# A change to a kernel

A Trainium2 kernel in raw Bass. Each change is traced through the code before it is run; then its result is given, and at the end why.

## The inputs

From the reference program:

~~~python
kernel_name = 'mk_conv_attn_hybrid_d2_conv_nhwc512_r4_eaf68a'
~~~

The reference program's inputs, by name, type and shape:

~~~text
x: float32 [16, 16, 16, 128]
L0_conv_w_qkv: float32 [1536, 128]
L0_conv_pos_embedding: float32 [15, 15]
L0_conv_w_out: float32 [128, 512]
L0_conv_b_out: float32 [128]
L1_attn_w_qkv: float32 [128, 384]
L1_attn_b_qkv: float32 [384]
L1_attn_w_out: float32 [128, 128]
L1_attn_b_out: float32 [128]
L1_ffn_router_w: float32 [8, 128]
L1_ffn_router_b: float32 [8]
L1_ffn_fc1_w: float32 [8, 512, 128]
L1_ffn_fc1_b: float32 [8, 512]
L1_ffn_fc2_w: float32 [8, 128, 256]
L1_ffn_fc2_b: float32 [8, 128]
~~~

## The kernel

This version passes the check below. Parts that the changes do not touch are left out, as marked.

~~~python
import numpy as np
import concourse.bass as bass
from concourse import mybir
from contextlib import ExitStack
B, C = 16, 128
TOK = 256
NTOK = B * TOK
H0, D0 = 16, 32
NCH = H0 * D0 // 128
WIN = 64
NWIN = TOK // WIN
H1, D1 = 8, 16
PAD1 = 32
QK1 = 2 * C
PIECES = 3
HROWS = PIECES * D1
MROW = 2 * HROWS
NPAIR = H1 // 2
W1COLS = 3 * C
E, HID, TOPK = 8, 256, 2
NFC = E * HID // 128
TS = 256
NS = TS // 128
REGION = NTOK
NULL_ROW = E * REGION
NT = (TOPK * NTOK - E) // TS + E
ROW = C + 2
WT = 4 * 128 + 2 * C + 5
STG = 4
XB = 6
YB = 3
GRP = 512
NGRP = NTOK // GRP
MAXT = NTOK // TS
AU, BU = 4, 8
GU = 10
QUAD = 4
ST_LAG = 5
PTBUFS = 8
TB = 4
RBUFS = 4
GATHER_AWAKE = 32
SCALE0 = D0 ** -0.5
SCALE1 = C ** -0.5
EPS = 1e-5
C0_DMAS, C1_DMAS, F_DMAS = (2 + NCH) * 16, 13 * 16, 16
GN_FIRST = B // 4
class Image:
    def __init__(self, j, half, par):
        self.j, self.half, self.par = j, half, par
    def cols(self, width):
        return slice(self.j * width, (self.j + 1) * width)
def wait(eng, sem, value):
    if value <= 0:
        return
    eng.wait_ge(sem, value)
def chunk_use(n):
    return n + n // NCH
def value_use(pr):
    return (NCH + 1) * pr + NCH
def turned_head(J, prev, n):
    k = n - ST_LAG
    if k >= 0:
        return [] if J is None else [(J, k)]
    return [] if prev is None else [(prev, k + BU)]
def maxima(J, prev, n):
    if n == QUAD:
        return [] if J is None else [(J, 0)]
    return [(prev, 1)] if n == 0 and prev is not None else []
def four_heads(J, n):
    return [(J, {3: 0, 5: QUAD}[n])] if J is not None and n in (3, 5) else []
def turned(J, prev, n):
    if n % 2:
        return []
    u = n // 2 - 1
    return [(x, u % AU) for x in ((J if u >= 0 else prev),) if x is not None]
def applied(J, prev, n):
    return turned(J, prev, n - 1) if n % 2 else []
def collected(J, prev, n):
    if n % 2:
        return []
    return applied(J, prev, n - 1) if n else ([] if prev is None else [(prev, 2)])
def values_made(G, A, n):
    if n % NCH:
        return []
    return [(x, (n // NCH - 1) % 2) for x in ((G if n else A),) if x is not None]
def hybrid_kernel(nc, x_tok, x_ch, w0, wo0, bo0, pos, mask, ident_d, gmat_d, sel_d, iota_d,
                  w1, bq1, bk1, bv1, wo1, bo1, rw, rb, f1, f1b, f2, f2b, out):
    f32, f32r, bf16, u32 = mybir.dt.float32, mybir.dt.float32r, mybir.dt.bfloat16, mybir.dt.uint32
    ALU, ACT, AX = mybir.AluOpType, mybir.ActivationFunctionType, mybir.AxisListType
    ctx = ExitStack()
    with ctx:
        def sb(name, shape, dt=f32):
            return ctx.enter_context(nc.sbuf_tensor(name, shape, dt))
        def sem(name):
            return ctx.enter_context(nc.semaphore(name))
        def sem2(name):
            return [sem(f"{name}{p}") for p in range(2)]
# ... lines 99 to 151 left out
        with ExitStack() as first:
            def sf(name, shape):
                return first.enter_context(nc.sbuf_tensor(name, shape, f32))
# ... lines 155 to 162 left out
        def sa_(name, shape, dt=f32):
            return attention.enter_context(nc.sbuf_tensor(name, shape, dt))
# ... lines 165 to 189 left out
        v1 = sa_("v1", [128, 2, 2, H1, PAD1])
        pa = sa_("pa", [128, AU, 8, WIN])
        mxa = sa_("mxa", [128, 2, 8])
        sma = sa_("sma", [128, 2, 8])
        rca = sa_("rca", [128, 2, 8])
# ... lines 195 to 228 left out
        slots = nc.dram_tensor("slots", (NULL_ROW + TS, ROW), f32).ap()
        ysl = nc.dram_tensor("ysl", (TOPK * NTOK + NT * TS, C), f32).ap()
        def bank(name):
            return ctx.enter_context(nc.psum_tensor(name, [128, 512], f32))
# ... lines 233 to 247 left out
        g_mm, g_ev = sem("g_mm"), sem("g_ev")
        sa_mm, sa_add, sa_max, sa_sub, sa_exp, sa_sum, sa_rcp, sa_nrm = (
            sem(n) for n in ("sa_mm", "sa_add", "sa_max", "sa_sub", "sa_exp", "sa_sum", "sa_rcp", "sa_nrm"))
        ta_mm, ta_ev, oa_mm, oa_ev = (sem(n) for n in ("ta_mm", "ta_ev", "oa_mm", "oa_ev"))
        sb_mm, sb_max, mt_mm, mt_ev, st_mm, st_exp = (
# ... lines 253 to 288 left out
        LAGS = (2, 1, 0, -1, -2, -3, -4, -5, -6)
        def peeled(i):
            return [Image(i + lag, (i + lag) // 2, (i + lag) % 2) if 0 <= i + lag < B else None for lag in LAGS]
        def pipeline(iteration, after=None):
            for i in range(-2, B + 6):
                iteration(*peeled(i))
                if after is not None:
                    after(i)
        def rows_landed(eng):
            for b in range(YB):
                eng.wait_ge(y_dma[b], 16 * NS * ((NT - 1 - b) // YB + 1))
        def projection(J, use):
            return pM if J.j < 2 and use % 2 else pG
        def projection_read(J, use):
            return J.j * GU + use - (1 if J.j < 2 else 0)
        GN_PARTS = (range(0, GN_FIRST), range(GN_FIRST, B))
# ... lines 305 to 370 left out
            def after(i):
                if i == B:
                    sp.wait_ge(sa_mm, B * AU)
                    sp.wait_ge(oa_mm, B * AU)
                    sp.dma_start(fw[:, :, 0:4 * 128], f1.rearrange("p (e k) -> p e k", e=E)).then_inc(d_fw, 16)
                    sp.dma_start(fw[:, :, 4 * 128:4 * 128 + 2 * C], f2.rearrange("p (e k) -> p e k", e=E)).then_inc(d_fw, 16)
                    sp.dma_start(fw[:, :, WT - 5:WT - 1], f1b.rearrange("p (e k) -> p e k", e=E)).then_inc(d_fw, 16)
                    sp.dma_start(fw[:, :, WT - 1], f2b.rearrange("e c -> c e"), allow_slow_non_contiguous=True)\
                      .then_inc(d_fw, 16)
# ... lines 380 to 401 left out
        def _(pool):
# ... lines 403 to 407 left out
            def group_roots(part):
                t = slice(GN_PARTS[part].start, GN_PARTS[part].stop)
                pool.wait_ge(gn_eps, part + 1)
                pool.tensor_tensor(grs[:, t], gsq[:, t], half[:, t], ALU.pow).then_inc(gn_pow, 1)
                pool.wait_ge(gn_pow, part + 1)
            group_roots(0)
            def image(j):
                return Image(j, j // 2, j % 2)
# ... lines 416 to 428 left out
            def depart(K, n):
                for J, (s, k) in departures(K, n):
                    if (s, k) == (0, 0):
                        scatter_ready(J)
                    scatter(J, s, k)
            def scatter_ready(J):
                pool.wait_ge(r_two, J.j + 1)
                pool.wait_ge(z_slot[J.par], J.half * 16 + 16)
                pool.wait_ge(q_w2, J.j + 1)
                pool.wait_ge(q_slot, J.j + 1)
            def scatter(J, s, k):
                pool.indirect_dma_start(
                    slots, bass.IndirectOffsetOnAxis(ap=slot[:, J.j % RBUFS, k, s:s + 1], axis=0),
                    rec[:, J.j % RBUFS, s, k, :], None).then_inc(slot_dma[J.j % RBUFS], 16)
            def iteration(X, G, A, M, Bm, T, R, L, K):
# ... lines 444 to 474 left out
                for n in range(8):
# ... lines 476 to 503 left out
                    if A is not None and n % 2 == 0:
                        u = n // 2
                        pool.wait_ge(sa_max, A.j * AU + (u + 1))
                        pool.tensor_tensor(pa[:, u, :, :], pa[:, u, :, :],
                                           mxa[:, u % 2, :].unsqueeze(2).to_broadcast([128, 8, WIN]),
                                           ALU.subtract).then_inc(sa_sub, 1)
                    if A is not None and n % 2 == 1:
                        u = n // 2
                        b = u % 2
                        pool.wait_ge(sa_rcp, A.j * AU + (u + 1))
                        pool.tensor_tensor(pa[:, u, :, :], pa[:, u, :, :],
                                           rca[:, b, :].unsqueeze(2).to_broadcast([128, 8, WIN]),
                                           ALU.mult).then_inc(sa_nrm, 1)
# ... lines 517 to 550 left out
        def _(a):
# ... lines 552 to 558 left out
            def iteration(X, G, A, M, Bm, T, R, L, K):
                def keys_or_queries(n):
                    a.wait_ge(g_mm, G.j * GU + (chunk_use(n) + 1))
                    if n < NCH:
                        wait(a, sa_mm, (G.j - 1) * AU)
                        a.activation(k0[:, G.par, n, :], projection(G, chunk_use(n))[:, 0:TOK], ACT.Copy).then_inc(g_ev, 1)
                    else:
                        wait(a, sa_mm, (G.j - 1) * AU)
                        if G.j < 2:
                            a.wait_ge(c_dve, (WVL, W1L)[G.j])
                        a.activation(q0[:, G.par, n - NCH, :], projection(G, chunk_use(n))[:, 0:TOK], ACT.Copy,
                                     scale=SCALE0).then_inc(g_ev, 1)
                for n in range(8):
# ... lines 572 to 621 left out
                    if A is not None and n % 2 == 1:
                        u = n // 2
                        a.wait_ge(sa_sub, A.j * AU + (u + 1))
                        a.activation(pa[:, u, :, :], pa[:, u, :, :], ACT.Exp).then_inc(sa_exp, 1)
                    if G is not None and n % 2 == 1:
                        keys_or_queries(n)
# ... lines 628 to 647 left out
                    for J, u in turned(A, M, n):
                        wait(a, ta_mm, J.j * AU + (u + 1))
                        wait(a, oa_mm, J.j * AU + (u - 1))
                        a.activation(pta[:, u % 2, :], pTA[:, :], ACT.Copy).then_inc(ta_ev, 1)
                    for J, q in maxima(Bm, T, n):
                        a.wait_ge(mt_mm, J.j * 2 + q + 1)
                        a.activation(q1[MROW:MROW + QUAD, J.par, 2 * q:2 * q + 2, :],
                                     pTB[MROW:MROW + QUAD, 0:TOK].unsqueeze(1).to_broadcast([QUAD, 2, TOK]),
                                     ACT.Copy).then_inc(mt_ev, 1)
            def after(i):
                if i == -1:
                    a.wait_ge(d_c1, C1_DMAS)
                    a.activation(w1s[:, 0:C], w1s[:, 0:C], ACT.Copy, scale=SCALE1).then_inc(c_act, 1)
                    a.wait_ge(c_act, W1S)
                    a.activation(w1h[:, :], w1s, ACT.Copy).then_inc(c_act, 1)
                    a.activation(bq1x[:, :], bq1s[:, :], ACT.Copy, scale=SCALE1).then_inc(c_act, 1)
            pipeline(iteration, after)
            a.wait_ge(ob_mm, B * BU)
            a.wait_ge(r_f, B)
            a.wait_ge(m_v, B)
            a.wait_ge(d_fw, 64)
            a.wait_ge(t_dexp, 1)
            def weights(t):
                if t >= STG:
                    a.wait_ge(y_ev, t - STG + 1)
                e = a.value_load(t_exp[0:1, t:t + 1], min_val=0, max_val=E - 1)
                a.activation(ws[:, t % STG, :], fw[:, bass.ds(e, 1), :].rearrange("p a k -> p (a k)"), ACT.Copy)\
                 .then_inc(e_w, 1)
            def gate(t):
                a.wait_ge(e_w, t + 1)
                a.wait_ge(e_h1, t + 1)
                wait(a, e_gat, t - 1)
                for c in range(2):
                    last = a.activation(sil[:, t % 2, c, :], (pSA, pSB)[t % 2][:, c * TS:(c + 1) * TS], ACT.Silu,
                                        bias=ws[:, t % STG, WT - 5 + c:WT - 4 + c])
                last.then_inc(e_sil, 1)
            def evict(t):
                a.wait_ge(e_y, t + 1)
                wait(a, y_T, t - 1)
                a.activation(yt[:, t % 2, :], (pOB, pOA)[t % 2][:, 0:TS], ACT.Identity,
                             bias=ws[:, t % STG, WT - 1:WT]).then_inc(y_ev, 1)
            weights(0)
            weights(1)
            for t in range(NT + 1):
                if t < NT:
                    gate(t)
                if t > 0:
                    evict(t - 1)
                if t + 2 < NT:
                    weights(t + 2)
            rows_landed(a)
            for g in range(NGRP):
                a.dma_start(yc[:, 1, g, :].rearrange("p (s c) -> p s c", c=C), ysl_v[1, g]).then_inc(y_in[g // 2], 16)
        @block.vector
        def _(v):
            def statistics(images, part):
                for j in images:
                    if j % 4 == 0:
                        v.wait_ge(d_x[j // 4], 16)
                    last = v.bn_stats(gst[:, j, :], xch[:, j * TOK:(j + 1) * TOK])
                last.then_inc(gn_own, 1)
                v.wait_ge(gn_own, 5 * part - 4)
                for j in images:
                    last = v.bn_aggr(gmv[:, j, :], gst[:, j, :])
                last.then_inc(gn_own, 1)
                v.wait_ge(gn_own, 5 * part - 3)
                t = slice(images.start, images.stop)
                v.tensor_tensor(gsq[:, t], gmv[:, t, 0], gmv[:, t, 0], ALU.mult).then_inc(gn_own, 1)
                v.wait_ge(gn_own, 5 * part - 2)
                v.tensor_tensor(gmv[:, t, 1], gmv[:, t, 1], gsq[:, t], ALU.add).then_inc(gn_e2, 1)
            def group_variance(images, part):
                t = slice(images.start, images.stop)
                v.wait_ge(gn_mm, part)
                v.tensor_copy(gsum[:, t, :], pOB[:, 2 * t.start:2 * t.stop].rearrange("p (b t) -> p b t", t=2))\
                 .then_inc(gn_cp, 1)
                v.wait_ge(gn_cp, part)
                v.tensor_tensor(gsq[:, t], gsum[:, t, 0], gsum[:, t, 0], ALU.mult).then_inc(gn_own, 1)
                v.wait_ge(gn_own, 5 * part - 1)
                v.tensor_tensor(gsq[:, t], gsum[:, t, 1], gsq[:, t], ALU.subtract).then_inc(gn_own, 1)
                v.wait_ge(gn_own, 5 * part)
                v.tensor_scalar(gsq[:, t], gsq[:, t], EPS, None, ALU.add).then_inc(gn_eps, 1)
            statistics(GN_PARTS[0], 1)
            group_variance(GN_PARTS[0], 1)
            v.wait_ge(c_act, W0H)
            v.tensor_tensor(w0l[:, :], w0s, w0h[:, :].bitcast(f32), ALU.subtract).then_inc(c_dve, 1)
            v.wait_ge(c_act, WVH)
            v.tensor_tensor(wvl[:, :], wvs, wvh[:, :].bitcast(f32), ALU.subtract).then_inc(c_dve, 1)
            v.wait_ge(d_mask, 16)
            v.wait_ge(d_pos, 16 * 16)
            for pr in range(2):
                for ky in range(8):
                    last = v.tensor_tensor(bias0[:, pr, :, ky], posr[:, :, 7 - ky], masks[:, pr, :, ky], ALU.add)
            last.then_inc(c_dve, 1)
            statistics(GN_PARTS[1], 2)
            v.wait_ge(z_pool, 3)
            v.tensor_scalar(later[:, :], laterf[:, :], 0.0, None, ALU.is_gt).then_inc(z_later, 1)
            def iteration(X, G, A, M, Bm, T, R, L, K):
                for n in range(8):
                    if L is not None and n == 2:
                        if L.j == 0:
                            v.wait_ge(d_f, F_DMAS)
                            v.wait_ge(z_pool, 5)
                        v.wait_ge(r_lg, L.j + 1)
                        if K is not None:
                            v.wait_ge(q_pos, K.j + 1)
                        v.tensor_tensor(lg[:, :, :], pTA[:, 0:2 * E].rearrange("p (s e) -> p s e", s=2), rbs[:, :, :],
                                        ALU.add).then_inc(r_lgev, 1)
                    if L is not None and n == 4:
                        v.wait_ge(q_top, L.j * 3 + 1)
                        wait(v, q_exp, L.j)
                        v.tensor_tensor(rdel[:, :, :], mx8[:, :, 1:2], mx8[:, :, 0:1], ALU.subtract).then_inc(q_d, 1)
                        for s in range(2):
                            last = v.max_index(ix8[:, s, :], mx8[:, s, :], lg[:, s, :])
                        last.then_inc(q_top, 1)
                    if K is not None and n == 0:
                        v.wait_ge(q_both, K.j + 1)
                        wait(v, q_pos, K.j)
                        v.tensor_tensor(ahead[:, 0, :], ahead[:, 1, :], both[:, 1 - K.par, 1, :], ALU.add).then_inc(q_fin, 1)
                        v.wait_ge(q_fin, K.j * 3 + 1)
                        v.tensor_tensor(ahead[:, 1, :], ahead[:, 0, :], both[:, K.par, 0, :], ALU.add).then_inc(q_a1, 1)
                    if K is not None and n == 1:
                        v.wait_ge(q_den, K.j + 1)
                        v.wait_ge(r_two, K.j + 1)
                        v.reciprocal(rec[:, K.j % RBUFS, :, 0, C:C + 1], rden[:, :, :]).then_inc(q_fin, 1)
                    if K is not None and n == 2:
                        v.wait_ge(q_pos, K.j + 1)
                        wait(v, q_mine, K.j)
                        v.tensor_tensor(place[:, :, :], pTA[:, 2 * E:4 * E].rearrange("p (s e) -> p s e", s=2),
                                        ebase[:, :].unsqueeze(1).to_broadcast([128, 2, E]), ALU.add).then_inc(q_place, 1)
                    if L is not None and n == 3:
                        v.wait_ge(r_lgev, L.j + 1)
                    if L is not None and n == 3:
                        for s in range(2):
                            last = v.max(mx8[:, s, :], lg[:, s, :])
                        last.then_inc(q_top, 1)
                    if K is not None and n == 4:
                        v.wait_ge(q_mine, K.j + 1)
                        v.tensor_reduce(slotf[:, :, :], mine[:, :, :, :], AX.X, ALU.add).then_inc(q_fin, 1)
                    if K is not None and n == 5:
                        v.wait_ge(q_fin, K.j * 3 + 3)
                        wait(v, slot_dma[K.j % RBUFS], K.j // RBUFS * 64)
                        v.tensor_copy(slot[:, K.j % RBUFS, :, :], slotf[:, :, :]).then_inc(q_slot, 1)
                    if M is not None and n == 3:
                        v.wait_ge(m_o, M.j + 1)
                        v.wait_ge(m_xb, M.j + 1)
                        wait(v, m_tb, M.j)
                        v.tensor_tensor(t1[:, :, :], pM[:, 0:TOK].rearrange("p (s c) -> p s c", s=2),
                                        xt[:, M.par, :, :], ALU.add).then_inc(m_t, 1)
                        v.wait_ge(m_t, M.j + 1)
                        for s in range(2):
                            last = v.bn_stats(st1[:, s, :], t1[:, s, :])
                        last.then_inc(m_st, 1)
                    if R is not None and n == 2:
                        v.wait_ge(r_o, R.j + 1)
                        v.wait_ge(m_tb, R.j + 1)
                        wait(v, res_dma, R.j * 16)
                        v.tensor_tensor(t2[:, :, :], pOB[:, 0:TOK].rearrange("p (s c) -> p s c", s=2),
                                        t1b[:, R.j % TB, :, :], ALU.add).then_inc(r_t, 1)
                    if K is not None and n == 2:
                        v.wait_ge(q_fin, K.j * 3 + 2)
                        v.tensor_tensor(rec[:, K.j % RBUFS, :, 1, C:C + 1], rec[:, K.j % RBUFS, :, 0, C:C + 1], rexp[:, :, :],
                                        ALU.mult).then_inc(q_w2, 1)
                    if T is not None and n == 7:
                        heads = pOB[:, :].rearrange("p (s h e) -> p s h e", s=2, e=PAD1)
                        v.wait_ge(ot_mm, T.j + 1)
                        v.reciprocal(rco[:, :, :], heads[:, :, :, D1]).then_inc(ot_rcp, 1)
                        wait(v, on_mm, T.j)
                        v.wait_ge(ot_rcp, T.j + 1)
                        v.tensor_tensor(on1[:, :, :, :], heads[:, :, :, 0:D1],
                                        rco[:, :, :].unsqueeze(3).to_broadcast([128, 2, H1, D1]), ALU.mult).then_inc(ot_nrm, 1)
                    if M is not None and n == 3:
                        v.wait_ge(m_st, M.j + 1)
                    if Bm is not None:
                        bank = (pSB, pSA)[n % 2]
                        v.wait_ge(sb_mm, Bm.j * BU + (n + 1))
                        r = MROW + n // 2 % 2 * 2
                        if Bm.j == 0:
                            v.wait_ge(z_pool, 8)
                        v.tensor_reduce(mxb[:, Bm.par, n // QUAD, n % 2, r:r + 2],
                                        bank[:, :].rearrange("p (a k) -> p a k", a=2), AX.X,
                                        ALU.max, negate=True).then_inc(sb_max, 1)
                    if M is not None and n == 6:
                        v.wait_ge(m_qhi, M.j + 1)
                        v.scalar_tensor_tensor(kst1[:, 1, :], pM[:, 0:TOK], bk1s[:, 0:1], kst1[:, 0, :].bitcast(f32),
                                               ALU.add, ALU.subtract).then_inc(m_klo, 1)
                        v.scalar_tensor_tensor(qst1[:, 2, :], pM[:, TOK:2 * TOK], bq1x[:, 0:1], qst1[:, 0, :].bitcast(f32),
                                               ALU.add, ALU.subtract).then_inc(m_qlo, 1)
                    if M is not None and n == 3:
                        for s in range(2):
                            last = v.bn_aggr(mv1[:, s, :], st1[:, s, :])
                        last.then_inc(m_ag, 1)
                        v.wait_ge(m_ag, M.j + 1)
                        v.tensor_scalar(rs1[:, :], mv1[:, :, 1], EPS, None, ALU.add).then_inc(m_eps, 1)
                    if R is not None and n == 4:
                        wait(v, r_two, R.j - 1)
                        v.wait_ge(r_pow, R.j + 1)
                        for s in range(2):
                            last = v.tensor_scalar(tn2[:, R.par, s, :], t2[:, s, :],
                                                   mv2[:, s, 0:1], rs2[:, s:s + 1], ALU.subtract, ALU.mult)
                        last.then_inc(r_tn, 1)
                    if A is not None and n % 4 == 0:
                        if A.j == 0 and n == 0:
                            v.wait_ge(c_dve, BIAS)
                        for u, bank in ((n // 2, pSA), (n // 2 + 1, pOA)):
                            v.wait_ge(sa_mm, A.j * AU + (u + 1))
                            wait(v, ta_mm, (A.j - 1) * AU + (u + 1))
                            v.tensor_tensor(pa[:, u, :, :].rearrange("p (r c) k -> p r c k", r=2),
                                            bank[:, :].rearrange("p (r c k) -> p r c k", r=2, c=NCH),
                                            bias0[:, :, :, :].rearrange("p r x y -> p r (x y)").unsqueeze(2)
                                            .to_broadcast([128, 2, NCH, WIN]), ALU.add).then_inc(sa_add, 1)
                    if A is not None and n % 4 == 0:
                        u = n // 2
                        b = u % 2
                        v.wait_ge(sa_add, A.j * AU + (u + 1))
                        wait(v, sa_sub, A.j * AU + (u - 1))
                        v.tensor_reduce(mxa[:, b, :], pa[:, u, :, :], AX.X, ALU.max).then_inc(sa_max, 1)
                    if M is not None and n == 5:
                        v.wait_ge(m_hi, M.j + 1)
                        v.tensor_tensor(t1l[:, :], pM[:, 0:TOK], t1h[:, :].bitcast(f32),
                                        ALU.subtract).then_inc(m_lo, 1)
                    if A is not None and n % 2 == 1:
                        u = n // 2
                        b = u % 2
                        v.wait_ge(sa_exp, A.j * AU + (u + 1))
                        v.tensor_reduce(sma[:, b, :], pa[:, u, :, :], AX.X, ALU.add).then_inc(sa_sum, 1)
                    if R is not None and n == 2:
                        v.wait_ge(r_t, R.j + 1)
                        for s in range(2):
                            last = v.bn_stats(st2[:, s, :], t2[:, s, :])
                        last.then_inc(r_st, 1)
                        v.wait_ge(r_st, R.j + 1)
                    if A is not None and n % 2 == 1:
                        v.wait_ge(sa_sum, A.j * AU + (u + 1))
                        wait(v, sa_nrm, A.j * AU + (u - 1))
                        v.reciprocal(rca[:, b, :], sma[:, b, :]).then_inc(sa_rcp, 1)
                    if A is not None and n % 4 == 1:
                        u = n // 2 + 1
                        b = u % 2
                        v.wait_ge(sa_add, A.j * AU + (u + 1))
                        wait(v, sa_sub, A.j * AU + (u - 1))
                        v.tensor_reduce(mxa[:, b, :], pa[:, u, :, :], AX.X, ALU.max).then_inc(sa_max, 1)
                    if R is not None and n == 2:
                        for s in range(2):
                            last = v.bn_aggr(mv2[:, s, :], st2[:, s, :])
                        last.then_inc(r_ag, 1)
                    if R is not None and n == 2:
                        v.wait_ge(r_ag, R.j + 1)
                        v.tensor_scalar(rs2[:, :], mv2[:, :, 1], EPS, None, ALU.add).then_inc(r_eps, 1)
                    if M is not None and n == 3:
                        wait(v, m_T, M.j)
                        v.wait_ge(m_pow, M.j + 1)
                        for s in range(2):
                            last = v.tensor_scalar(tn1[:, s, :], t1[:, s, :],
                                                   mv1[:, s, 0:1], rs1[:, s:s + 1], ALU.subtract, ALU.mult)
                        last.then_inc(m_tn, 1)
                    if L is not None and n == 5:
                        v.wait_ge(q_top, L.j * 3 + 2)
                        if K is not None:
                            v.wait_ge(q_mine, K.j + 1)
                        v.tensor_tensor(chose[:, :, :, :], iota[:, :].unsqueeze(1).unsqueeze(1).to_broadcast([128, 2, 2, E]),
                                        ix8[:, :, 0:2].rearrange("p s k -> p k s").unsqueeze(3).to_broadcast([128, 2, 2, E]),
                                        ALU.is_equal).then_inc(q_top, 1)
                    if L is not None and n == 7:
                        v.wait_ge(q_exp, L.j + 1)
                        v.tensor_scalar(rden[:, :, :], rexp[:, :, :], 1.0, None, ALU.add).then_inc(q_den, 1)
            def after(i):
                if i == -1:
                    v.wait_ge(c_act, W1H)
                    v.tensor_tensor(w1l[:, :], w1s, w1h[:, :].bitcast(f32), ALU.subtract).then_inc(c_dve, 1)
                    group_variance(GN_PARTS[1], 2)
            pipeline(iteration, after)
            v.wait_ge(ob_mm, B * BU)
            v.wait_ge(q_a1, B)
            v.tensor_tensor(total[:, :], ahead[:, 1, :], both[:, (B - 1) % 2, 1, :], ALU.add).then_inc(t_tot, 1)
            v.wait_ge(z_pool, 6)
            v.tensor_scalar(upto[:, :, :], upto[:, :, :], 0.0, None, ALU.is_ge).then_inc(t_chain, 1)
            v.wait_ge(t_mm, 1)
            v.tensor_copy(cnt[:, :], pM[:, 0:E]).then_inc(t_cnt, 1)
            v.wait_ge(t_cnt, 1)
            v.tensor_tensor(over[:, :, :], cnt[:, :].unsqueeze(2).to_broadcast([128, E, MAXT]),
                            step_n[:, :].unsqueeze(1).to_broadcast([128, E, MAXT]), ALU.is_gt).then_inc(t_chain, 1)
            v.wait_ge(t_chain, 2)
            v.tensor_reduce(tiles_e[:, :], over[:, :, :], AX.X, ALU.add).then_inc(t_chain, 1)
            v.wait_ge(t_chain, 3)
            v.tensor_tensor(sums_e[:, :, :], tiles_e[:, :].unsqueeze(1).to_broadcast([128, E, E]), upto[:, :, :],
                            ALU.mult).then_inc(t_chain, 1)
            v.wait_ge(t_chain, 4)
            v.tensor_reduce(ends_e[:, :], sums_e[:, :, :], AX.X, ALU.add).then_inc(t_chain, 1)
            v.wait_ge(t_chain, 5)
            v.tensor_tensor(past[:, :, :], tile_n[:, :].unsqueeze(2).to_broadcast([128, NT, E]),
                            ends_e[:, :].unsqueeze(1).to_broadcast([128, NT, E]), ALU.is_ge).then_inc(t_chain, 1)
            v.wait_ge(t_chain, 6)
            v.tensor_reduce(of_e[:, :], past[:, :, :], AX.X, ALU.add).then_inc(t_chain, 1)
            v.tensor_tensor(pastn[:, :, :], past[:, :, :], tiles_e[:, :].unsqueeze(1).to_broadcast([128, NT, E]),
                            ALU.mult).then_inc(t_chain, 1)
            v.wait_ge(t_chain, 7)
            v.tensor_scalar(t_exp[:, :], of_e[:, :], float(E - 1), None, ALU.min).then_inc(t_dexp, 1)
            v.wait_ge(t_chain, 8)
            v.tensor_reduce(begun[:, :], pastn[:, :, :], AX.X, ALU.add).then_inc(t_chain, 1)
            v.wait_ge(t_chain, 9)
            v.tensor_tensor(within[:, :], tile_n[:, :], begun[:, :], ALU.subtract).then_inc(t_chain, 1)
            v.wait_ge(t_chain, 10)
            v.tensor_scalar(within[:, :], within[:, :], float(TS), None, ALU.mult).then_inc(t_chain, 1)
            v.wait_ge(t_chain, 11)
            v.scalar_tensor_tensor(first_row[:, :], of_e[:, :], float(REGION), within[:, :], ALU.mult, ALU.add)\
             .then_inc(t_chain, 1)
            v.wait_ge(t_chain, 12)
            v.tensor_scalar(t_row[:, :], first_row[:, :], float(NULL_ROW), None, ALU.min).then_inc(t_drow, 1)
            def use_of_tiles():
                v.tensor_tensor(own[:, :, :], iota[:, :].unsqueeze(1).to_broadcast([128, NT, E]),
                                of_e[:, :].unsqueeze(2).to_broadcast([128, NT, E]), ALU.is_equal).then_inc(t_chain, 1)
                v.wait_ge(t_chain, 13)
                v.tensor_tensor(ownn[:, :, :], own[:, :, :], cnt[:, :].unsqueeze(1).to_broadcast([128, NT, E]),
                                ALU.mult).then_inc(t_chain, 1)
                v.wait_ge(t_chain, 14)
                v.tensor_reduce(left[:, :], ownn[:, :, :], AX.X, ALU.add).then_inc(t_chain, 1)
                v.wait_ge(t_chain, 15)
                v.tensor_tensor(left[:, :], left[:, :], within[:, :], ALU.subtract).then_inc(t_chain, 1)
                v.wait_ge(t_chain, 16)
                v.tensor_tensor(valid[:, :, :], left[:, :].unsqueeze(2).to_broadcast([128, NT, NS]),
                                row_n[:, :].unsqueeze(1).to_broadcast([128, NT, NS]), ALU.is_gt).then_inc(t_chain, 1)
                v.wait_ge(t_chain, 17)
                v.tensor_tensor(unused[:, :, :], valid[:, :, :], spare[:, :, :],
                                ALU.mult).then_inc(t_chain, 1)
                v.wait_ge(t_chain, 18)
                v.tensor_tensor(unused[:, :, :], spare[:, :, :], unused[:, :, :],
                                ALU.subtract).then_inc(t_valid, 1)
            def tokens(t):
                v.wait_ge(e_xT, t + 1)
                wait(v, e_h2, t - 1)
                v.tensor_copy(xs[:, t % 2, :], pG[:, 0:TS]).then_inc(e_x, 1)
            def gated(t):
                v.wait_ge(e_h2, t + 1)
                v.wait_ge(e_sil, t + 1)
                wait(v, e_y, t - 1)
                for c in range(2):
                    last = v.scalar_tensor_tensor(act[:, t % 2, c, :], (pTA, pTB)[t % 2][:, c * TS:(c + 1) * TS],
                                                  ws[:, t % STG, WT - 3 + c:WT - 2 + c], sil[:, t % 2, c, :],
                                                  ALU.add, ALU.mult)
                last.then_inc(e_gat, 1)
            def rows_out(t):
                v.wait_ge(x_dma[t % XB], 16 * (t // XB + 1))
                wait(v, y_dma[t % YB], 16 * NS * (t // YB))
                wait(v, e_dst, 2 * t)
                v.tensor_tensor(dsf[:, :], xt2[:, t % XB, :, C + 1].bitcast(u32), valid[:, t, :], ALU.mult)\
                 .then_inc(e_dst, 1)
                v.wait_ge(e_dst, 2 * t + 1)
                v.tensor_tensor(dst[:, t % YB, :], dsf[:, :], unused[:, t, :], ALU.add).then_inc(e_dst, 1)
            def weighted(t):
                v.wait_ge(y_T, t + 1)
                v.tensor_tensor(yo[:, t % YB, :, :], pM[:, 0:TS].rearrange("p (s c) -> p s c", s=NS),
                                xt2[:, t % XB, :, C:C + 1].to_broadcast([128, NS, C]), ALU.mult).then_inc(y_w, 1)
            v.wait_ge(t_dexp, 1)
            tokens(0)
            use_of_tiles()
            v.wait_ge(t_valid, 1)
            for t in range(NT + 2):
                if t + 1 < NT:
                    tokens(t + 1)
                if 0 <= t - 2:
                    rows_out(t - 2)
                if t < NT:
                    gated(t)
                if 0 <= t - 2:
                    weighted(t - 2)
            for g in range(NGRP):
                if g == 0:
                    v.wait_ge(res_dma, 16 * B)
                v.wait_ge(y_in[g // 2], 64)
                v.tensor_tensor(yc[:, 0, g, :], yc[:, 0, g, :], res2[:, g * GRP:(g + 1) * GRP], ALU.add).then_inc(o_one, 1)
                if g % 2 == 1:
                    v.wait_ge(o_one, g + 1)
                    v.tensor_tensor(yc[:, 0, g, :], yc[:, 0, g, :], yc[:, 1, g, :], ALU.add).then_inc(o_odd, 1)
        @block.tensor
        def _(pe):
            def split_product(out_, wh, wl, xh, xl):
                pe.matmul(out_, wh, xh, start=True, stop=False)
                pe.matmul(out_, wl, xh, start=False, stop=False)
                return pe.matmul(out_, wh, xl, start=False, stop=True)
            def keep_awake(bank, count):
                for _ in range(count):
                    pe.matmul(bank[:, :], w0h[:, 0:128], w0h[:, 0:512], start=True, stop=True)
            def group_means(part):
                images = GN_PARTS[part]
                pe.wait_ge(gn_e2, part + 1)
                pe.matmul(pOB[:, 2 * images.start:2 * images.stop], gmat,
                          gmv[:, images.start:images.stop, :].rearrange("p b t -> p (b t)"),
                          start=True, stop=True).then_inc(gn_mm, 1)
            pe.wait_ge(d_gm, 16)
            group_means(0)
            def iteration(X, G, A, M, Bm, T, R, L, K):
                def keys_or_queries(n):
                    if n == 0:
                        if G.j == 0:
                            pe.wait_ge(c_act, W0H)
                            keep_awake(pSB, 6)
                        pe.wait_ge(x_l, G.j + 1)
                        if G.j == 0:
                            pe.wait_ge(c_dve, W0L)
                        if G.j == 1:
                            pe.wait_ge(gn_cp, 1)
                            group_means(1)
                    wait(pe, g_ev, projection_read(G, chunk_use(n)))
                    c = NCH + n if n < NCH else n - NCH
                    split_product(projection(G, chunk_use(n))[:, 0:TOK], w0h[:, c * 128:(c + 1) * 128], w0l[:, c * 128:(c + 1) * 128],
                                  xnh[:, G.par, :], xnl[:, G.par, :]).then_inc(g_mm, 1)
                for n in range(8):
                    if A is not None and M is not None and Bm is None:
                        keep_awake(pSB, 1)
                    if G is None and Bm is not None and M is not None:
                        if n > 0 or A is None:
                            pe.wait_ge(g_ev, B * GU)
                            keep_awake(pG, 2)
                    elif A is None and R is not None and (T is not None or n in (3, 5)):
                        keep_awake(pG, 4)
                    if Bm is not None:
                        if n % 2 == 0:
                            pe.wait_ge(kq_dma[Bm.par][n // 2], Bm.half * 48 + 48)
                        wait(pe, sb_max, Bm.j * BU + (n - 1))
                        if A is not None and n % 2 == 1:
                            pe.wait_ge(sa_add, A.j * AU + (n // 2 + 1))
                        if R is not None and n == 6:
                            pe.wait_ge(r_f, R.j + 1)
                        pe.matmul((pSB, pSA)[n % 2][:, :], q1[0:MROW, Bm.par, n // 2, n % 2 * 128:(n % 2 + 1) * 128],
                                  kbd1[Bm.par][0:MROW, n // 2, :, :].rearrange("p a k -> p (a k)"), start=True, stop=True)\
                          .then_inc(sb_mm, 1)
                    if R is not None and n == 5:
                        pe.wait_ge(r_tn, R.j + 1)
                        if Bm is not None:
                            pe.wait_ge(sb_max, Bm.j * BU + n)
                        for s in range(2):
                            mm = pe.transpose(pSB[:, s * 128:(s + 1) * 128], tn2[:, R.par, s, :], ident[:, :])
                        mm.then_inc(r_T, 1)
                    if A is not None and n % 4 == 0:
                        u = n // 2
                        if u == 0:
                            pe.wait_ge(g_ev, A.j * GU + (chunk_use(2 * NCH - 1) + 1))
                        wait(pe, sa_add, A.j * AU + u)
                        wait(pe, oa_ev, A.j * AU - 1 if u == 0 else A.j * AU + 1)
                        if Bm is not None:
                            wait(pe, sb_max, Bm.j * BU + n)
# ... lines 1089 to 1133 left out
                    for J, u in applied(A, M, n):
# ... lines 1135 to 1138 left out
                        if A is not None and n % 4 == 1:
                            pe.wait_ge(sa_add, A.j * AU + n // 2 + 2)
                        for w in range(NWIN):
                            for jj in range(2):
# ... lines 1143 to 1162 left out
                    for J, u in turned(A, M, n):
# ... lines 1164 to 1171 left out
                        for jj in range(4):
                            mm = pe.transpose(pTA[:, jj * 128:(jj + 1) * 128],
                                              pa[:, u, 2 * jj:2 * jj + 2, :].rearrange("p h k -> p (h k)"),
                                              ident[:, :])
                        mm.then_inc(ta_mm, 1)
# ... lines 1177 to 1242 left out
            def turn_tokens(t):
                pe.wait_ge(x_dma[t % XB], 16 * (t // XB + 1))
                wait(pe, e_x, t)
                for n in range(NS):
                    mm = pe.transpose(pG[:, n * 128:(n + 1) * 128], xt2[:, t % XB, n, 0:C], ident[:, :])
                mm.then_inc(e_xT, 1)
            def hidden(t, first_piece, bank, done):
                for c in range(2):
                    w = slice((first_piece + c) * 128, (first_piece + c + 1) * 128)
                    mm = pe.matmul(bank[:, c * TS:(c + 1) * TS], ws[:, t % STG, w], xs[:, t % 2, :],
                                   start=True, stop=True)
                mm.then_inc(done, 1)
            def projected(t):
                y = (pOB, pOA)[t % 2]
                pe.wait_ge(e_gat, t + 1)
                wait(pe, y_ev, t - 1)
                for c in range(2):
                    w = slice(4 * 128 + c * C, 4 * 128 + (c + 1) * C)
                    mm = pe.matmul(y[:, 0:TS], ws[:, t % STG, w], act[:, t % 2, c, :], start=(c == 0), stop=(c == 1))
                mm.then_inc(e_y, 1)
            def turn_rows(t):
                pe.wait_ge(y_ev, t + 1)
                if t == 0:
                    pe.wait_ge(t_cnt, 1)
                wait(pe, y_w, t)
                for n in range(NS):
                    mm = pe.transpose(pM[:, n * 128:(n + 1) * 128], yt[:, t % 2, n * 128:(n + 1) * 128], ident[:, :])
                mm.then_inc(y_T, 1)
# ... lines 1271 to 1287 left out
def kernel(x, L0_conv_w_qkv, L0_conv_pos_embedding, L0_conv_w_out, L0_conv_b_out, L1_attn_w_qkv, L1_attn_b_qkv,
# ... lines 1289 to 1292 left out
    def host(a):
        return np.asarray(a)
# ... lines 1295 to 1308 left out
    iota = np.tile(np.arange(E, dtype=np.float32), (128, 1))
    def padded(a):
        a = a.reshape((H1, D1) + a.shape[1:])
        return np.concatenate([a, np.zeros_like(a)], axis=1).reshape((H1 * PAD1,) + a.shape[2:])
    w1 = host(L1_attn_w_qkv)
    bq = host(L1_attn_b_qkv)
    def twice(a):
        a = a.reshape(a.shape[:-1] + (2, 1, 64))
        return np.concatenate([a, a], axis=-2).reshape(a.shape[:-3] + (QK1,))
# ... lines 1318 to 1344 left out
    args = [nc.dram_tensor(n, a.shape, mybir.dt.from_np(a.dtype), kind="ExternalInput").ap()
            for n, a in arrays.items()]
    out = nc.dram_tensor("out_dram", (NTOK, C), mybir.dt.float32, kind="ExternalOutput").ap()
# ... lines 1348 to 1352 left out
~~~

## The check

Each version is built for the chip and then run in the instruction-level simulator with its race detector on. The run must end, and the outputs must be finite and agree with the reference within bounds. A version can fail by a data race, a semaphore race, a deadlock, NaN or inf, wrong values, a read of memory that it has not written, or a refusal by the build. The simulator fills memory that was never written with NaN and refuses most reads of bytes that still belong to an earlier tile.

## Change 1, to the kernel above

~~~diff
--- before.py
+++ after.py
@@ -845,6 +845,12 @@
                             last = v.tensor_scalar(tn2[:, R.par, s, :], t2[:, s, :],
                                                    mv2[:, s, 0:1], rs2[:, s:s + 1], ALU.subtract, ALU.mult)
                         last.then_inc(r_tn, 1)
+                    if A is not None and n % 2 == 0:
+                        u = n // 2
+                        b = u % 2
+                        v.wait_ge(sa_add, A.j * AU + (u + 1))
+                        wait(v, sa_sub, A.j * AU + (u - 1))
+                        v.tensor_reduce(mxa[:, b, :], pa[:, u, :, :], AX.X, ALU.max).then_inc(sa_max, 1)
                     if A is not None and n % 4 == 0:
                         if A.j == 0 and n == 0:
                             v.wait_ge(c_dve, BIAS)
@@ -855,12 +861,6 @@
                                             bank[:, :].rearrange("p (r c k) -> p r c k", r=2, c=NCH),
                                             bias0[:, :, :, :].rearrange("p r x y -> p r (x y)").unsqueeze(2)
                                             .to_broadcast([128, 2, NCH, WIN]), ALU.add).then_inc(sa_add, 1)
-                    if A is not None and n % 4 == 0:
-                        u = n // 2
-                        b = u % 2
-                        v.wait_ge(sa_add, A.j * AU + (u + 1))
-                        wait(v, sa_sub, A.j * AU + (u - 1))
-                        v.tensor_reduce(mxa[:, b, :], pa[:, u, :, :], AX.X, ALU.max).then_inc(sa_max, 1)
                     if M is not None and n == 5:
                         v.wait_ge(m_hi, M.j + 1)
                         v.tensor_tensor(t1l[:, :], pM[:, 0:TOK], t1h[:, :].bitcast(f32),
@@ -880,12 +880,6 @@
                         v.wait_ge(sa_sum, A.j * AU + (u + 1))
                         wait(v, sa_nrm, A.j * AU + (u - 1))
                         v.reciprocal(rca[:, b, :], sma[:, b, :]).then_inc(sa_rcp, 1)
-                    if A is not None and n % 4 == 1:
-                        u = n // 2 + 1
-                        b = u % 2
-                        v.wait_ge(sa_add, A.j * AU + (u + 1))
-                        wait(v, sa_sub, A.j * AU + (u - 1))
-                        v.tensor_reduce(mxa[:, b, :], pa[:, u, :, :], AX.X, ALU.max).then_inc(sa_max, 1)
                     if R is not None and n == 2:
                         for s in range(2):
                             last = v.bn_aggr(mv2[:, s, :], st2[:, s, :])
~~~

### Trace

1. Hunks in order.
 - Hunk 1 adds a vector block on `n % 2 == 0`, with `u = n // 2` and `b = u % 2`. It waits on `sa_add` and `sa_sub`, reduces `pa[:, u]` into `mxa[:, b, :]`, and increments `sa_max`. It stands after the `r_tn` block and ahead of the `n % 4 == 0` add block.
 - Hunk 2 removes the max block for `n % 4 == 0` (u = 0, 2) that stood behind the add block, with its two waits.
 - Hunk 3 removes the max block for `n % 4 == 1` (u = 1, 3) that stood behind `rca`'s reciprocal, with its two waits.
 - No buffer, shape, bank or semaphore is new.

2. Counts of `sa_max`. Before, the maxima were u=0 at n=0, u=1 at n=1, u=2 at n=4 and u=3 at n=5. After, they are u=0, 1, 2, 3 at n=0, 2, 4, 6. That is still four increments per image in u order, so pool's `pool.wait_ge(sa_max, A.j * AU + (u + 1))` keeps its meaning. Pool issues the subtraction for u at n=2u, which is the same n as the new maximum. The counts agree.

3. Operand legality. The `tensor_reduce` text is identical to the removed ones: SBUF input `pa[:, u, :, :]` of [128, 8, 64] reduced along X into [128, 8]. The operands raise no new legality question.

4. Overwrite of `mxa[:, b, :]`. The slot for u was last read by pool's subtraction u-2, and `wait(v, sa_sub, A.j * AU + (u - 1))` needs exactly that subtraction complete. For A.j=0, u=0 the value is -1 and `wait` returns at once. For u=2 the value is 1, and pool's subtraction 0 at n=0 does not depend on u=2. That reuse is guarded.

5. Who fills `pa` before the maximum reads it? The writer is the add block, `for u, bank in ((n // 2, pSA), (n // 2 + 1, pOA))`, ending `.then_inc(sa_add, 1)`. It runs at n=0 for u=0, 1 and at n=4 for u=2, 3. The reader waits `v.wait_ge(sa_add, A.j * AU + (u + 1))`, so data order is demanded by a semaphore. The question is whether the wait can be met where it now stands.

6. First trip. `LAGS` puts A at lag 0, so A.j = i and the first A is at i=0. There M, Bm, T, R, L and K are all at negative indices, hence None, so their blocks issue nothing. At n=0 the first vector instruction of the iteration is the new block's `wait_ge(sa_add, 0 * 4 + 1)`.
 The only `then_inc(sa_add, ...)` printed is in the vector add block, which now follows this wait in the same instruction stream. The Trainium skill's architecture page gives each engine its own stream and program counter, so the vector sequencer does not reach the add until the wait is met. `sa_add` is 0 at this point.

7. Could another engine raise `sa_add`? Parts of pool, scalar and tensor are left out, but the vector body is printed whole. Its four adds per image already account for `AU = 4`: PE's `pe.wait_ge(sa_add, A.j * AU + n // 2 + 2)` and the scaled thresholds count exactly these. An extra increment elsewhere would shift every such threshold. So no other source fits the printed counts.

8. Does the vector engine get as far as i=0? `after(-1)` waits on `c_act` W1H and, in `group_variance(GN_PARTS[1], 2)`, on `gn_mm` ≥ 2. PE issues `group_means(1)` with G.j=1, at i=0, n=0, guarded by `gn_cp` 1 and `gn_e2` 2, both produced earlier by vector. The diff leaves these alone, and none of them depends on the vector engine's A blocks of i=0. The vector stream arrives at the new wait.

9. What follows from that stall. Pool at n=0 waits `sa_max` ≥ 1, which comes from the vector reduce behind the unmet wait. Scalar at n=1 waits `sa_sub` ≥ 1 from pool. PE's waits on `sa_add` also stay unmet. Nothing outside this circle raises `sa_add`.

10. Other trips, for completeness. At n=2, u=1 would need `sa_add` 2, already issued at n=0, and n=6 with u=3 would be equally satisfiable. At n=4, u=2 needs `sa_add` 3, but only 2 adds have been issued, so the same fault appears there. For a later image, A.j=1 at n=0 needs 5 with 4 issued.

11. Weighing. The slot reuse and `sa_max` counts hold. The vector queue waits on its own later increment at i=0, n=0, on every schedule, before any altered access could race or give wrong data. The forecast is a hang, found either as a deadlock by the simulator or by a check before it.

Verdict before the run: it deadlocks (chance of passing: 2 in 100).

### Result

The version deadlocked.

~~~text
DeadlockException: Deadlock detected!
simulate(): machine quiescent with 38 timeline(s) still parked — deadlock:
  core 0 I-1092: parked on SemWait { wait: SyncWait { sync_type: semaphore, id: 133, ant_name: Some("sa_max"), wait_mode: sem_ge_imm, wait_value: Some(1), wait_reg: None }, receive_overhead_ns: 35 }
  core 0 I-2405: parked on SemWait { wait: SyncWait { sync_type: semaphore, id: 134, ant_name: Some("sa_sub"), wait_mode: sem_ge_imm, wait_value: Some(1), wait_reg: None }, receive_overhead_ns: 8 }
[cut]
~~~

## Trying a fix

Step 6 found this fault; step 10 lists its recurrences. I-1092 is pool parked on `sa_max` 1, and I-2405 is scalar on `sa_sub` 1, the circle in step 9. The vector line awaiting `sa_add` is cut. The maximum must follow the adds at n=0 and n=4.

~~~diff
--- before.py
+++ after.py
@@ -846,10 +846,4 @@
                                                    mv2[:, s, 0:1], rs2[:, s:s + 1], ALU.subtract, ALU.mult)
                         last.then_inc(r_tn, 1)
-                    if A is not None and n % 2 == 0:
-                        u = n // 2
-                        b = u % 2
-                        v.wait_ge(sa_add, A.j * AU + (u + 1))
-                        wait(v, sa_sub, A.j * AU + (u - 1))
-                        v.tensor_reduce(mxa[:, b, :], pa[:, u, :, :], AX.X, ALU.max).then_inc(sa_max, 1)
                     if A is not None and n % 4 == 0:
                         if A.j == 0 and n == 0:
@@ -862,4 +856,10 @@
                                             bias0[:, :, :, :].rearrange("p r x y -> p r (x y)").unsqueeze(2)
                                             .to_broadcast([128, 2, NCH, WIN]), ALU.add).then_inc(sa_add, 1)
+                    if A is not None and n % 2 == 0:
+                        u = n // 2
+                        b = u % 2
+                        v.wait_ge(sa_add, A.j * AU + (u + 1))
+                        wait(v, sa_sub, A.j * AU + (u - 1))
+                        v.tensor_reduce(mxa[:, b, :], pa[:, u, :, :], AX.X, ALU.max).then_inc(sa_max, 1)
                     if M is not None and n == 5:
                         v.wait_ge(m_hi, M.j + 1)
~~~

The adds now precede each maximum that reads them, so `sa_add` can reach every threshold. The single even-step block stays, with four `sa_max` increments per image in u order. The remaining risk is the move of u=1 and u=3 to n=2 and n=6, behind other vector waits there. Pool needs them only at those steps, so a second circle through left-out lines seems unlikely. Chance of passing: 90 in 100.

The patched version passed the check.

The pass confirms that all waits in the simulated run are met with each maximum behind its adds; the patched version was not run on a chip. The patch cures the fault and keeps the single `n % 2 == 0` block. It gives up only the change's placing of that block ahead of the adds. Both edits ran together as one move.

## Why change 1 failed

The rule comes from the code and from the Trainium skill's PSUM page, which calls the VectorE queue strict FIFO: a queue must not wait for a count that only its own later increments can reach. Before the change the adds stood ahead of both maximum blocks in the vector stream, so each wait found its increment already issued. A chip would hang too, by the same in-order stream; not run.

The trace in hindsight. The forecast was right, and step 6 decided it; the arithmetic of steps 2 and 10 holds when recounted. Step 9, and the fix text after it, wrongly call the stall a circle that takes in pool and scalar: the vector queue waits on itself alone, scalar waits behind pool, and pool behind vector. Nor do all of PE's waits on `sa_add` stay unmet, as step 9 says: `wait(pe, sa_add, A.j * AU + u)` has the value 0 at A.j=0, u=0 and issues nothing.

Step 7 rested on left-out pool, scalar and tensor lines for the lack of another `sa_add` source, and step 8 on an unprinted call of `keys_or_queries` on the tensor engine. The parked waits fit a stall at the first image. The patched version settles step 8: its vector stream is the same up to this wait, and it passed. Given that, the parked pool wait shows that no other source met the `sa_add` wait in the failing run.

To carry over. When a block is moved within one engine's instruction stream, find where each semaphore it waits on is raised; if the only source is that same stream, enough increments must come earlier in it to reach the awaited count, checked at the first trip and at the later ones.
